# A change to a kernel

A Trainium2 kernel in Tile. Each change is traced through the code before it is run; then its result is given, and at the end why.

## The inputs

From the reference program:

~~~python
kernel_name = 'mk_metaformer_d4_conv_nhwc96_8481a1'
~~~

The reference program's inputs, by name, type and shape:

~~~text
x: float32 [4, 64, 64, 96]
L0_conv_ln_gamma: float32 [96]
L0_conv_ln_beta: float32 [96]
L0_conv_W_in: float32 [96, 4896]
L0_conv_b_in: float32 [4896]
L0_conv_W_out: float32 [96, 96]
L0_conv_b_out: float32 [96]
L0_ffn_W1: float32 [384, 96]
L0_ffn_b1: float32 [384]
L0_ffn_W2: float32 [96, 384]
L0_ffn_b2: float32 [96]
L1_conv_in_proj_w: float32 [384, 96]
L1_conv_conv_w: float32 [192, 1, 3, 3]
L1_conv_conv_b: float32 [192]
L1_conv_x_proj_weight: float32 [4, 38, 192]
L1_conv_dt_projs_weight: float32 [4, 192, 6]
L1_conv_dt_projs_bias: float32 [4, 192]
L1_conv_A_logs: float32 [768, 16]
L1_conv_Ds: float32 [768]
L1_conv_out_norm_w: float32 [192]
L1_conv_out_norm_b: float32 [192]
L1_conv_out_proj_w: float32 [96, 192]
L1_ffn_W1: float32 [384, 96]
L1_ffn_b1: float32 [384]
L1_ffn_W2: float32 [96, 384]
L1_ffn_b2: float32 [96]
L2_conv_in_proj_w: float32 [384, 96]
L2_conv_conv_w: float32 [192, 1, 3, 3]
L2_conv_conv_b: float32 [192]
L2_conv_x_proj_weight: float32 [4, 38, 192]
L2_conv_dt_projs_weight: float32 [4, 192, 6]
L2_conv_dt_projs_bias: float32 [4, 192]
L2_conv_A_logs: float32 [768, 16]
L2_conv_Ds: float32 [768]
L2_conv_out_norm_w: float32 [192]
L2_conv_out_norm_b: float32 [192]
L2_conv_out_proj_w: float32 [96, 192]
L2_ffn_W1: float32 [384, 96]
L2_ffn_b1: float32 [384]
L2_ffn_W2: float32 [96, 384]
L2_ffn_b2: float32 [96]
L3_conv_in_proj_w: float32 [384, 96]
L3_conv_conv_w: float32 [192, 1, 3, 3]
L3_conv_conv_b: float32 [192]
L3_conv_x_proj_w: float32 [4, 38, 192]
L3_conv_dt_w: float32 [4, 192, 6]
L3_conv_dt_b: float32 [4, 192]
L3_conv_A_logs: float32 [768, 16]
L3_conv_Ds: float32 [768]
L3_conv_ln_g: float32 [192]
L3_conv_ln_b: float32 [192]
L3_conv_out_proj_w: float32 [96, 192]
L3_ffn_W1: float32 [384, 96]
L3_ffn_b1: float32 [384]
L3_ffn_W2: float32 [96, 384]
L3_ffn_b2: float32 [96]
~~~

## The kernel

This version passes the check below. Parts that the changes do not touch are left out, as marked.

~~~python
from contextlib import ExitStack
import numpy as np
import concourse.bass as bass
import concourse.tile as tile
from concourse import mybir
from concourse._compat import with_exitstack
from concourse.masks import make_identity
F32 = mybir.dt.float32
F16 = mybir.dt.float16
BF16 = mybir.dt.bfloat16
F8 = mybir.dt.float8e5
AF = mybir.ActivationFunctionType
ALU = mybir.AluOpType
NB = 4
HW = 64
L = HW * HW
C = 96
NS = 16
DI = 192
R = 6
HID = 4 * C
T = 1024
MM = 512
G = MM // 128
NSTRIP = L // MM
SR = MM // HW
NSEG = L // T
PAD = HW + 2
CHUNKS = (((0, 0), (64, 1)), ((64, 0), (0, 1)), ((128, 0), (128, 1)))
NB3 = 96
NC2 = 2 * NS
XPW = NB3 + 2 * R
W_IN = 0
W_OUT = W_IN + 6 * 128
W_CW = W_OUT + 2 * C
W_CB = W_CW + 9 + 6
W_DTB = W_CB + 2
W_AL = W_DTB + 6
W_DS = W_AL + 6 * NS
W_LN = W_DS + 6
W_XP = W_LN + 4
W_SSM = W_XP + 6 * XPW
LG, LQ = C // 32, NS // 4
LT = LG * LQ
# ... lines 45 to 52 left out
F_N = F_B2 + C
class InOrder:
    def __init__(self, tc, engine):
        self.tc, self.engine, self.last = tc, engine, None
    def __getattr__(self, name):
        f = getattr(self.engine, name)
        def call(*a, **k):
            ins = f(*a, **k).ins
            if self.last is not None:
                self.tc.add_manual_dep(
                    ins,
                    self.last,
                    mybir.DependencyInfo(mybir.DependencyClass.NoSync, mybir.DependencyReason.DATA),
                    reason="in order",
                )
            self.last = ins.name
        return call
class Chain:
    def __init__(self, gen, need=False):
        self.gen, self.need, self.done = gen, need, False
@with_exitstack
def metaformer(ctx: ExitStack, tc: tile.TileContext, x, l0_ab, l0_rest, ssm, ffn, out):
    nc = tc.nc
    pe, act, dve, pool, sp = (
        InOrder(tc, e) for e in (nc.tensor, nc.scalar, nc.vector, nc.gpsimd, nc.sync)
    )
    pools = {
        n: ctx.enter_context(tc.tile_pool(name=f"sb{n}", bufs=n)) for n in (1, 2, 3, 4, 5, 6, 13)
    }
    dram = ctx.enter_context(tc.tile_pool(name="dram", bufs=6, space=bass.MemoryType.DRAM))
    pbc = ctx.enter_context(tc.tile_pool(name="pbc", bufs=2, space=bass.MemoryType.PSUM))
    def sb(bufs, tag, shape, dtype=F32):
        return pools[bufs].tile(shape, dtype, tag=tag, name=tag)
    def const(name, shape, dtype=F32):
        return pools[1].tile(shape, dtype, name=name)
    wides = []
    def wide():
        return wides[0].tile([128, T], F32, tag="bc", name="bc")
    banks = {"free": 2, "back": 0, "pool": pbc}
    def bank(name):
        banks["free"] -= 1
        return banks["pool"].tile([128, MM], F32, tag="ps", name=name)
    def release():
        banks["back"] += 1
    def settle():
        banks["free"] += banks["back"]
        banks["back"] = 0
    def pump(chain):
        if chain is None or chain.done:
            return False
        if callable(chain.need):
            if not chain.need():
                return False
        elif chain.need and banks["free"] < 1:
            return False
        try:
            chain.need = next(chain.gen)
        except StopIteration:
            chain.done = True
        return True
    def drain(chain, others=lambda: None, until=lambda: False):
        while chain is not None and not chain.done and not until():
            if not pump(chain):
                others()
            settle()
    ident = const("ident", [128, 128])
    make_identity(nc, ident)
    twice = const("twice", [128, 128])
    for k in range(2):
        p = slice(64 * k, 64 * k + 64)
        dve.tensor_copy(twice[p, 0:64], ident[p, p])
        dve.tensor_copy(twice[p, 64:128], ident[p, p])
    stacked = twice[:, 0:64]
    mod32 = sb(3, "h", [NB3, 32])
    dve.tensor_tensor(mod32, ident[0:NB3, 0:32], ident[0:NB3, 32:64], ALU.add)
    dve.tensor_tensor(mod32, mod32, ident[0:NB3, 64:96], ALU.add)
    sel = const("sel", [NB3, NS, 128], BF16)
    for n in range(NS):
        for k in range(2):
            at = NS * k + n
            dve.tensor_copy(
                sel[:, n, 64 * k : 64 * k + 64], mod32[:, at : at + 1].to_broadcast([NB3, 64])
            )
    fold = const("fold", [128, 32])
    dve.tensor_tensor(fold, ident[:, 0:32], ident[:, 32:64], ALU.add)
    dve.tensor_tensor(fold, fold, ident[:, 64:96], ALU.add)
    dve.tensor_tensor(fold, fold, ident[:, 96:128], ALU.add)
    ones = const("ones", [128, 1])
    pool.memset(ones, 1.0)
    minus = const("minus", [128, 1])
    pool.memset(minus, -1.0)
    small = {}
    for i, e in enumerate((1e-5, 1e-6)):
        small[e] = const(f"small{i}", [128, 1])
        pool.memset(small[e], e)
    ffw = []
    for layer in range(4):
# ... lines 150 to 160 left out
    class Norm:
        def __init__(self):
            t = sb(13, "norm", [128, 3, G])
            self.v, self.r, self.nm = (t[:, i, :] for i in range(3))
            self.known = False
        def measure(self, src, width, e):
            st = sb(5, "st", [128, G, 6])
            mv = sb(5, "mv", [128, G, 2])
            for g in range(G):
                dve.bn_stats(st[:, g, :], src[:, g, 0:width])
                if g % 2:
                    yield
# ... lines 173 to 175 left out
            act.activation(self.v, mv[:, :, 1], AF.Identity, bias=small[e])
            act.activation(self.nm, mv[:, :, 0], AF.Copy, scale=-1.0)
            pending.append(self)
        def settle(self):
            act.activation(self.r, self.r, AF.Exp, scale=-0.5)
            yield
            refine(self.r, self.v)
            pool.tensor_tensor(self.nm, self.nm, self.r, ALU.mult)
    pending = []
    def logarithms():
        for n in pending:
            act.activation(n.r, n.v, AF.Ln)
            n.known = True
        pending.clear()
    def refine(r, v):
        t = sb(5, "t", [128, G])
        pool.tensor_tensor(t, r, r, ALU.mult)
        pool.tensor_tensor(t, t, v, ALU.mult)
        pool.tensor_scalar(t, t, -0.5, 1.5, ALU.mult, ALU.add)
        pool.tensor_tensor(r, r, t, ALU.mult)
    def normalise(dst, src, width, r, nm):
        for g in range(G):
            act.activation(
                dst[:, g, 0:width],
                src[:, g, 0:width],
                AF.Identity,
                bias=nm[:, g : g + 1],
                scale=r[:, g : g + 1],
            )
    def transpose_strip(ps, src, lo, hi):
        for g in range(G):
            pe.transpose(ps[0 : hi - lo, 128 * g : 128 * g + 128], src[:, g, lo:hi], ident)
    def tokens(d, s):
        return d[s * MM : (s + 1) * MM, :].rearrange("(g p) c -> p g c", p=128)
    class Weights:
        def __init__(self, layer):
            self.layer, self.xp = layer, None
            self.w = sb(2, "w", [128, W_XP])
            sp.dma_start(out=self.w, in_=ssm[layer - 1, :, 0:W_XP])
        def derive(self):
            w = self.w
            self.decay = sb(2, "decay", [128, 6 * NS])
            act.activation(self.decay, w[:, W_AL:W_DS], AF.Exp)
            dve.tensor_scalar(self.decay, self.decay, -1.0, None, ALU.mult)
            skip = sb(2, "skip", [128, 3])
            dve.tensor_tensor(skip, w[:, W_DS : W_DS + 3], w[:, W_DS + 3 : W_DS + 6], ALU.add)
            self.skip = sb(2, "skipd", [128, 3, 64])
            for c in range(3):
                dve.tensor_scalar(self.skip[:, c, :], stacked, skip[:, c : c + 1], None, ALU.mult)
        def load_xp(self):
            if self.xp is None:
                self.xp = sb(1, "xp", [128, 6 * XPW])
                sp.dma_start(out=self.xp, in_=ssm[self.layer - 1, :, W_XP:W_SSM])
        def derive_taps(self, some):
            if 0 in some:
                self.lo = sb(1, "tap_lo", [128, 9, 128])
                self.hi = sb(1, "tap_hi", [128, 6, 128])
            for t in some:
                src, dst = (ident, self.lo[:, t, :]) if t < 9 else (twice, self.hi[:, t - 9, :])
                act.activation(dst, src, AF.Copy, scale=self.w[:, W_CW + t : W_CW + t + 1])
    weights = {}
    class Image:
        pass
    def join_orders(im, s, hold):
        yr, yc = hold["in"].pop(s)
        if s + 1 < NSTRIP:
            load_y(im, s + 1, hold)
        cols_a, part_c = hold["cols"]
        yt = sb(2, "yt", [128, G, DI])
        def join(ps, g):
            t0, r0 = 128 * g, SR * s + 2 * g
            o, hi = ps[:, g % 2, 0:128], ps[:, g % 2, 128:DI]
            pe.matmul(o, yr[:, t0 : t0 + 128], ident, start=True, stop=False)
            for r in range(2):
                v = cols_a.rearrange("p (c r) -> p r c", r=HW)[:, r0 + r, :]
                pe.matmul(o[64 * r : 64 * r + 64], v, ident, start=False, stop=True)
            yield
            pe.matmul(hi, yc[:, t0 : t0 + 128], ident[0:64, 0:64], start=True, stop=False)
            for r in range(2):
                for k in range(2):
                    p = slice(64 * k, 64 * k + 64)
                    v = part_c.rearrange("p (c r) -> p r c", r=HW)[p, r0 + r, :]
                    q = 64 * r + 32 * k
                    pe.matmul(
                        hi[q : q + 32], v, ident[p, p], start=False, stop=True, tile_position=(64 * k, q)
                    )
        for pair in range(2):
            ps = bank("y_t")[:, 0 : 2 * DI].rearrange("p (g c) -> p g c", g=2)
            yield from join(ps, 2 * pair)
            yield
            yield from join(ps, 2 * pair + 1)
            yield
            act.copy(yt[:, 2 * pair : 2 * pair + 2, :], ps)
            release()
            yield pair == 0
        yield
        norm = Norm()
        yield from norm.measure(yt, DI, 1e-5)
        hold["y", s] = yt, norm
    def mixer_out(im, layer, s, hold):
        w = weights[layer].w
        yt, norm = hold.pop(("y", s))
        zl, zh, xr = load_z(im, s)
        yield from norm.settle()
        yield
# ... lines 281 to 283 left out
        g = []
        for i, (a, b, z) in enumerate(((0, 128, zl), (128, 192, zh))):
            ps = bank("y_c")
            transpose_strip(ps, yt, a, b)
            yield
            v = sb(1, f"u{i}", [128, MM])
            m = b - a
            sc, bias = (w[0:m, W_LN + 2 * i + k : W_LN + 2 * i + k + 1] for k in range(2))
            act.activation(v[0:m], ps[0:m], AF.Identity, bias=bias, scale=sc)
            release()
            yield i == 0
            g.append(v)
# ... lines 296 to 300 left out
        yield True
        ps = bank("out_proj")
        for q in range(G):
            t = slice(128 * q, 128 * q + 128)
            o = ps[:, C * q : C * q + C]
            pe.matmul(o, g[0][:, t], w[:, W_OUT : W_OUT + C], start=True, stop=False)
            pe.matmul(o, g[1][0:64, t], w[0:64, W_OUT + C : W_OUT + 2 * C], start=False, stop=True)
            yield
        yield
        x1 = sb(2, "x1", [128, G, C])
        dve.tensor_tensor(x1, xr, ps[:, 0 : G * C].rearrange("p (g c) -> p g c", g=G), ALU.add)
        release()
        yield
        norm = Norm()
        yield from norm.measure(x1, C, 1e-5)
        hold["x", s] = x1, norm
    def load_x(im, s):
        xr = sb(2, "xr", [128, G, C])
        sp.dma_start(out=xr, in_=tokens(im.x, s))
        return xr
    def load_y(im, s, hold):
        t = slice(s * MM, (s + 1) * MM)
        yr, yc = sb(3, "pad0", [128, MM]), sb(3, "pad1", [64, MM])
        sp.dma_start(out=yc, in_=im.y[2, 0:64, t])
        sp.dma_start(out=yr[0:64], in_=im.y[0, 0:64, t])
        sp.dma_start(out=yr[64:128], in_=im.y[1, 0:64, t])
        hold["in"][s] = yr, yc
    def load_z(im, s):
        t = slice(s * MM, (s + 1) * MM)
        zl, zh = sb(2, "zl", [128, MM]), sb(2, "zh", [64, MM])
        sp.dma_start(out=zl, in_=im.z[0:128, t])
        sp.dma_start(out=zh, in_=im.z[128:DI, t])
        return zl, zh, load_x(im, s)
    def measure_x(im, s, hold):
        x1 = load_x(im, s)
        yield
        yield
        norm = Norm()
        yield from norm.measure(x1, C, 1e-5)
        hold["x", s] = x1, norm
    def feed_forward(im, layer, s, hold, dst):
        w1, w2, b = ffw[layer]
        x1, norm = hold.pop(("x", s))
# ... lines 344 to 348 left out
        yield True
        ps = bank("ff_xt")
        transpose_strip(ps, xh, 0, C)
        yield
# ... lines 353 to 355 left out
        dve.tensor_copy(xq, ps[0:C], saturate=False)
        release()
        yield True
        hq = sb(1, "hq", [128, 3, MM], F8)
        late = None
        for i in range(3):
            ps = bank("ff_h")
            pe.matmul(ps, w1[:, 128 * i : 128 * i + 128], xq, start=True, stop=True)
            if late is not None:
                pool.tensor_copy(hq[:, i - 1, :], late, saturate=False)
            yield
            h = sb(2, "ff_h", [128, MM], F16)
            act.copy(h, ps)
            release()
            late = sb(2, "ff_h2", [128, MM], F16)
            act.activation(late, h, AF.Relu, bias=b[:, i : i + 1])
# ... lines 372 to 374 left out
        yield True
        ps = bank("ff_y")
        for g in range(G):
            for i in range(3):
                pe.matmul(
                    ps[:, C * g : C * g + C],
                    hq[:, i, 128 * g : 128 * g + 128],
# ... lines 382 to 387 left out
        y = sb(1, "ff_y", [128, G, C], F16)
        act.copy(y, ps[:, 0 : G * C].rearrange("p (g c) -> p g c", g=G))
        release()
        yield
        pool.tensor_tensor(y, y, b[:, None, 3 : 3 + C].to_broadcast([128, G, C]), ALU.add)
# ... lines 393 to 396 left out
        yield
        sp.dma_start(out=tokens(dst, s), in_=x2)
        if layer < 3:
            yield
            norm = hold["norm", s] = Norm()
            yield from norm.measure(x2, C, 1e-6)
    def normalise_in(im, s, hold):
        xr = hold["in"].pop(s)
        if s + 1 < NSTRIP:
            hold["in"][s + 1] = load_x(im, s + 1)
        norm = hold.pop(("norm", s))
# ... lines 408 to 411 left out
        yield True
        ps = bank("in_xt")
        transpose_strip(ps, xh, 0, C)
        yield
        hold["xt"] = sb(1, "hq", [C, MM])
        act.copy(hold["xt"], ps[0:C])
        release()
    def project_in(im, layer, s, hold):
        w, xt = weights[layer].w, hold["xt"]
        pads = [sb(3, f"pad{i}", [128, SR + 2, PAD]) for i in range(2)]
        before = hold["pads"].get(s - 1)
        for i, p in enumerate(pads):
            pool.memset(p[:, :, 0:1], 0.0)
            pool.memset(p[:, :, PAD - 1 : PAD], 0.0)
            m = 128 if i == 0 else 64
            if s == 0:
                pool.memset(p[0:m, 0, :], 0.0)
            if s == NSTRIP - 1:
                pool.memset(p[0:m, SR + 1, :], 0.0)
        hold["pads"][s] = pads
        inner = slice(1, 1 + HW)
        for i, p in enumerate(pads):
            yield True
            ps = bank("in_proj")
            pe.matmul(ps, w[0:C, W_IN + 128 * i : W_IN + 128 * i + 128], xt, start=True, stop=True)
            yield
            v = ps.rearrange("p (h w) -> p h w", w=HW)
            m = 128 if i == 0 else 64
            act.copy(p[0:m, 1 : 1 + SR, inner], v[0:m])
            if i == 1:
                act.copy(p[64:128, 0:SR, inner], v[64:128])
            if before is not None:
                act.copy(before[i][0:m, SR + 1, inner], v[0:m, 0, :])
                act.copy(p[0:m, 0, inner], before[i][0:m, SR, inner])
            release()
        zs = []
        for i, m in ((0, 128), (1, 64)):
            yield True
            o = W_IN + 256 + 128 * i
            ps = bank("z")
            pe.matmul(ps[0:m], w[0:C, o : o + m], xt, start=True, stop=True)
            yield
            z = sb(2, "zl" if i == 0 else "zh", [m, MM])
            act.copy(z, ps[0:m])
            release()
            zs.append(z)
        hold["z"][s] = zs
    def take_in(im, layer, s, hold):
        yield from normalise_in(im, s, hold)
        yield
        yield from project_in(im, layer, s, hold)
    def gate_z(im, s, hold):
        if s < NSTRIP:
            for z in hold["z"][s]:
                act.activation(z, z, AF.Silu)
    def store_z(im, s, hold):
        if s < NSTRIP:
            t = slice(s * MM, (s + 1) * MM)
            for z, a in zip(hold["z"].pop(s), (0, 128)):
                sp.dma_start(out=im.z[a : a + z.shape[0], t], in_=z)
    def convolve(im, layer, s, hold):
        lo, hi = hold["pads"].pop(s)
        taps = weights[layer]
        w = taps.w
        raw = []
        groups = (
            [(taps.lo[:, t, :], lo[:, t // 3 : t // 3 + SR, t % 3 : t % 3 + HW]) for t in range(9)],
            [(taps.hi[:, t, :], hi[:, 0:SR, t : t + HW]) for t in range(3)]
            + [(taps.hi[0:64, 3 + t, :], hi[0:64, 2 : 2 + SR, t : t + HW]) for t in range(3)],
        )
        for i, group in enumerate(groups):
            ps = bank("conv")
            for at, (lhs, rhs) in enumerate(group):
                pe.matmul(ps, lhs, rhs, start=at == 0, stop=at == len(group) - 1)
                yield
            v = sb(1, f"u{i}", [128, MM])
            act.copy(v, ps)
            release()
            yield i == 0
            raw.append(v)
        for i, v in enumerate(raw):
            act.activation(v, v, AF.Silu, bias=w[:, W_CB + i : W_CB + i + 1])
        gate_z(im, s + 1, hold)
        yield
        yield
        store_z(im, s + 1, hold)
        t = slice(s * MM, (s + 1) * MM)
        cols_a, part_c = hold["cols"]
        sp.dma_start(out=im.u[0, 0:64, t], in_=raw[0][0:64])
        sp.dma_start(out=im.u[1, 0:64, t], in_=raw[0][64:128])
        sp.dma_start(out=im.u[2, 0:64, t], in_=raw[1][0:64])
        for p, src, dst, c0, nc_ in (
            (slice(0, 128), raw[0], cols_a, 0, HW),
            (slice(0, 64), raw[1], part_c, 0, HW // 2),
            (slice(64, 128), raw[1], part_c, HW // 2, HW // 2),
        ):
            pool.tensor_copy(
                dst[p].rearrange("p (c r) -> p r c", r=HW)[:, SR * s : SR * s + SR, :],
                src[p].rearrange("p (r c) -> p r c", c=HW)[:, :, c0 : c0 + nc_],
            )
            if p.start or p.stop == 128:
                yield
        if s == NSTRIP - 1:
            yield
            sp.dma_start(out=im.u[1, 64:128, :], in_=cols_a[0:64])
            sp.dma_start(out=im.u[0, 64:128, :], in_=cols_a[64:128])
            for k in range(2):
                sp.dma_start(
                    out=im.u[2, 64:128, k * L // 2 : (k + 1) * L // 2],
                    in_=part_c[64 * k : 64 * k + 64],
                )
    def between(im, layer, dst=None):
        hold = {"in": {}, "pads": {}, "z": {}}
        new = dram.tile([L, C], F32, tag="x", name="x") if dst is None else dst
        def columns():
            return sb(1, "cols_a", [128, L]), sb(1, "part_c", [128, L // 2])
        def first():
            if layer:
                cols_a, part_c = hold["cols"] = columns()
                sp.dma_start(out=cols_a[0:64], in_=im.y[1, 64:128, :])
                sp.dma_start(out=cols_a[64:128], in_=im.y[0, 64:128, :])
                for k in range(2):
                    sp.dma_start(
# ... lines 535 to 537 left out
                load_y(im, 0, hold)
            for _ in range(9 if layer else 3):
                yield
        yield [Chain(first())]
        done = {"y": 0, "x": 0, "end": 0}
        def joins():
            for s in range(NSTRIP):
                yield lambda: done["x"] > s - 2
                yield True
                yield from join_orders(im, s, hold)
                done["y"] += 1
        def mixers():
            for s in range(NSTRIP):
                yield lambda: done["end"] > s - 2 and (
                    layer == 0 or (done["y"] > s and hold["y", s][1].known)
                )
                if layer:
                    yield from mixer_out(im, layer, s, hold)
                else:
                    yield from measure_x(im, s, hold)
                done["x"] += 1
        def feeds():
            for s in range(NSTRIP):
                yield lambda: done["x"] > s and hold["x", s][1].known
                yield from feed_forward(im, layer, s, hold, new)
                done["end"] += 1
        yield [Chain(f()) for f in (feeds, mixers, joins)[: 3 if layer else 2]]
        if dst is not None:
            return
        def second():
            if layer + 1 not in weights:
                weights[layer + 1] = Weights(layer + 1)
                for _ in range(4):
                    yield
                weights[layer + 1].derive()
                for t in range(0, 15, 3):
                    yield
                    weights[layer + 1].derive_taps(range(t, t + 3))
            im.x = new
            im.u = dram.tile([3, 128, L], F32, tag="u", name="u")
            im.z = dram.tile([DI, L], F32, tag="z", name="z")
            hold["cols"] = columns()
            hold["in"][0] = load_x(im, 0)
            yield
            yield
        yield [Chain(second())]
        done = {"in": 0, "out": 0}
        def takes():
            for s in range(NSTRIP):
                yield lambda: done["out"] > s - 3
                yield from take_in(im, layer + 1, s, hold)
                done["in"] += 1
        def convolves():
            yield lambda: done["in"] > 0
            gate_z(im, 0, hold)
            yield
            yield
            store_z(im, 0, hold)
            for s in range(NSTRIP):
                yield lambda: done["in"] > min(s + 1, NSTRIP - 1)
                yield True
                yield from convolve(im, layer + 1, s, hold)
                done["out"] += 1
        yield [Chain(f()) for f in (convolves, takes)]
    class Job:
        def __init__(self, rounds, rate=1.4, patience=17):
            self.rounds, self.rate, self.credit = rounds, rate, 0.0
            self.patience, self.waited = patience, 0
            self.chains, self.done = [], False
        def step(self):
            self.credit = min(self.credit + self.rate, 3.0)
            while self.credit >= 1 and not self.done:
                self.credit -= 1
                while not self.done and all(c.done for c in self.chains):
                    if pending:
                        break
                    self.chains = next(self.rounds, None)
                    self.done = self.chains is None
                if self.done:
                    break
                if any([pump(c) for c in self.chains]) or not pending:
                    self.waited = 0
                    continue
                self.waited += 1
                if self.waited >= self.patience:
                    logarithms()
                    self.waited = 0
        def finish(self, eager=False):
            while not self.done:
                self.step()
                if eager and pending:
                    logarithms()
                settle()
    class Item:
        def __init__(self, im, layer, d, seg, chunk):
            self.im, self.layer, self.d, self.seg, self.chunk = im, layer, d, seg, chunk
            self.first, self.last = (seg == 0, seg == NSEG - 1) if d == 0 else (seg == NSEG - 1, seg == 0)
    class Segment:
        pass
    def load_segment(item):
        sg = Segment()
        t = slice(item.seg * T, (item.seg + 1) * T)
        sg.steps = False
        sg.us = [sb(4, "u", [128, T]) for _ in range(3)]
        for c in range(3):
            sp.dma_start(out=sg.us[c], in_=item.im.u[c, :, t])
        weights[item.layer].load_xp()
        sg.bs = sb(2, "bs", [NB3, T], BF16)
        sg.cs = dram.tile([NC2, T], F32, tag="cs", name="cs")
        return sg
    def prepare_segment(item, sg):
        xp = weights[item.layer].xp
        rows = sg.rows = sb(1, "rows", [128, T])
        for k in range(2):
            cols = slice(k * MM, (k + 1) * MM)
            ps = bank("x_proj")
            for c in range(3):
                o = (3 * item.d + c) * XPW
                pe.matmul(
                    ps[0:XPW], xp[:, o : o + XPW], sg.us[c][:, cols], start=c == 0, stop=c == 2
                )
                if c:
                    yield
            bs = sg.bs[:, cols]
            act.copy(rows[0:XPW, cols], ps[0:XPW])
            sg.steps = k == 1
            act.copy(bs[0:32], ps[0:32])
            yield
            rem = rows[64:96, cols]
            dve.tensor_tensor(rem, ps[0:32], bs[0:32], ALU.subtract)
            release()
            yield
            for p in (32, 64):
                act.copy(bs[p : p + 32], rem)
            yield k == 0
        sp.dma_start(out=sg.cs, in_=rows[NC2 : 2 * NC2])
        pool.tensor_tensor(sg.bs[64:96], rows[64:96], sg.bs[64:96], ALU.subtract)
    def prepare_chunk(item):
        w, sg = weights[item.layer].w, item.sg
        i = 3 * item.d + item.chunk
        bias = w[:, W_DTB + i : W_DTB + i + 1]
        f = w[NB3 : NB3 + 2 * R, W_IN + 128 * i : W_IN + 128 * (i + 1)]
        delta, du = sb(2, "delta", [128, T]), sb(2, "du", [128, T])
        for k in range(2):
            cols = slice(k * MM, (k + 1) * MM)
            ps = bank("dt_proj")
            pe.matmul(ps, f, sg.rows[NB3 : NB3 + 2 * R, cols], start=True, stop=True)
            yield
            act.activation(delta[:, cols], ps, AF.Identity, bias=bias)
            release()
            yield k == 0
        act.activation(delta, delta, AF.Softplus)
# ... lines 690 to 694 left out
    def next_segment(items):
        sg = load_segment(items[0])
        for i in items:
            i.sg = sg
        yield
        yield
        yield True
        yield from prepare_segment(items[0], sg)
    def scans(stages, jobs, pac):
        items = [
            Item(im, layer, d, seg if d == 0 else NSEG - 1 - seg, chunk)
            for im, layer in stages
            for d in range(2)
            for seg in range(NSEG)
            for chunk in range(3)
        ]
        at = lambda q: items[q] if 0 <= q < len(items) else None
        sg = load_segment(items[0])
        for i in items[:3]:
# ... lines 714 to 716 left out
        tiles = [(i, n) for i in items for n in range(NS)]
        last = len(tiles) - 1
        live = {}
        carries = {}
        per = 2 * NSEG * 3
        def start(i):
            if i.first:
                carries[i.chunk] = sb(2, f"carry{i.chunk}", [128, NS])
                pool.memset(carries[i.chunk], 0.0)
            i.carry = carries[i.chunk]
        def c_rows(k):
            i, n = tiles[k]
            c = live[k, "c"] = sb(6, "c", [128, T])
            for half in range(2):
                row = NS * half + n
                sp.dma_start(
                    out=c[64 * half : 64 * half + 64],
                    in_=i.sg.cs[row : row + 1, :].to_broadcast([64, T]),
                )
        def decays(k):
            i, n = tiles[k]
            da = live[k, "da"] = sb(3, "da", [128, T])
            at = (3 * i.d + i.chunk) * NS + n
            act.activation(da, i.delta, AF.Exp, scale=weights[i.layer].decay[:, at : at + 1])
        def b_rows(k):
            i, n = tiles[k]
            b = live[k, "b"] = wide()
            for half in range(2):
                cols = slice(half * MM, (half + 1) * MM)
                pe.matmul(
                    b[:, cols], sel[:, n, :], i.sg.bs[:, cols], start=True, stop=True
                )
        def scan(k, beside):
# ... lines 750 to 753 left out
            h = live[k, "h"] = sb(3, "h", [128, T])
            step = slice(None, None, -1 if i.d else 1)
            dve.tensor_tensor_scan(
                h[:, step],
# ... lines 758 to 763 left out
        def carry(k):
            i, n = tiles[k]
            if not i.last:
                end = 0 if i.d else T - 1
                act.copy(i.carry[:, n : n + 1], live[k, "h"][:, end : end + 1])
        def times_c(k):
            i, n = tiles[k]
            c = live[k, "c"]
            pool.tensor_tensor(c, live.pop((k, "h")), c, ALU.mult)
        def add_quarters(i, v, lhs, start, stop):
            for k in range(2):
                for j in range(2):
                    p = slice(64 * j, 64 * j + 64)
                    o = 64 * (j ^ k)
                    pe.matmul(
                        i.acc[o : o + 64, j * MM : (j + 1) * MM],
                        lhs[p],
                        v[p, k * MM : (k + 1) * MM],
                        start=start,
                        stop=stop,
                        tile_position=(64 * j, o),
                    )
        def accumulate(k):
            i, n = tiles[k]
            h = live.pop((k, "c"))
            if n == 0:
                i.acc = pac.tile([128, T], F32, tag="acc", name="acc")
                if i.d == 0:
                    add_quarters(i, i.sg.us[i.chunk], weights[i.layer].skip[:, i.chunk, :], True, False)
                else:
                    add_quarters(i, i.yf, stacked, True, False)
            add_quarters(i, h, stacked, False, n == NS - 1)
        def take(i):
            i.y = sb(2, "y", [128, T])
            act.copy(i.y, i.acc)
        def store(i):
            for j in range(2):
                for k in range(2):
                    o = 64 * (j ^ k)
                    t = i.seg * T + k * MM
                    sp.dma_start(
                        out=i.im.y[i.chunk, 64 * j : 64 * j + 64, t : t + MM],
                        in_=i.y[o : o + 64, j * MM : (j + 1) * MM],
                    )
# ... lines 808 to 815 left out
        def work():
            while working and working[0].done:
                working.pop(0)
            if working:
                working[0].step()
        for k in range(last + 5):
            q, n = divmod(k, NS)
            if k <= last:
                item = items[q]
                nxt = at(q + 1)
                if n == 0:
                    if q % per == 0:
                        item.im.y = dram.tile([3, 128, L], F32, tag="y", name="y")
                        working += jobs[q // per]
                    if item.chunk == 2:
                        drain(segment, work, lambda: nxt.sg.steps)
                    chain = Chain(prepare_chunk(nxt), True) if nxt is not None else None
                if item.chunk == 1 and n == 4 and at(q + 2) is not None:
                    if q % per == per - 2:
                        for job in jobs[q // per][:1]:
                            while not job.done:
                                work()
                                settle()
                    segment = Chain(next_segment(items[q + 2 : q + 5]))
                if n == 8 and nxt is not None:
                    start(nxt)
                if n == 8 and nxt is not None and nxt.d == 1:
                    nxt.yf = sb(2, "y", [128, T])
                    sp.dma_start(out=nxt.yf, in_=nxt.im.y[nxt.chunk, :, nxt.seg * T : (nxt.seg + 1) * T])
            def beside():
                pump(chain)
                pump(segment)
                if n == 13:
                    drain(chain, work)
                    if item.chunk == 2:
                        drain(segment, work)
                work()
            full = items[(k - 4) // NS] if k >= 4 and (k - 4) % NS == NS - 1 else None
            if full is not None:
                take(full)
# ... lines 856 to 876 left out
    def gated(images, job, pac):
        blocks = [sb(4, "u", [128, T]) for _ in range(4)] + [sb(2, "w", [128, T])]
        for i, v in enumerate(blocks):
            n = min(T, 3 * LT * 128 - i * T)
            sp.dma_start(out=v[0:C, 0:n], in_=l0_ab[:, i * T : i * T + n])
        rest = sb(1, "e", [128, T])
# ... lines 883 to 885 left out
        def block(kind, i):
            b = kind * LT + i
            return blocks[b // 8][0:C, b % 8 * 128 : b % 8 * 128 + 128]
        def col(i):
            return bias[:, i : i + 1]
        b_out = bias[:, L0_BO - L0_BIAS : L0_N - L0_BIAS]
        class Strip:
            pass
        def load(im, s):
            st = Strip()
            st.im, st.s = im, s
            st.xr = sb(2, "x1", [128, G, C])
            sp.dma_start(out=st.xr, in_=tokens(im.src, s))
            return st
        def prepare(st):
            norm, again = Norm(), Norm()
# ... lines 902 to 915 left out
            yield
            act.activation(again.r, again.r, AF.Exp, scale=-0.5)
            yield
            refine(again.r, again.v)
# ... lines 920 to 924 left out
            yield True
            ps = bank("l0_xt")
            transpose_strip(ps, xh, 0, C)
            yield
            at = 3 * LT + 2
            rows = sb(1, ("rows", "xp")[st.s % 2], [C, 2, MM])
            st.xn, st.gate = rows[:, 0, :], rows[:, 1, :]
            act.activation(
                st.xn, ps[0:C], AF.Identity, bias=col(at + 2)[0:C], scale=col(at + 1)[0:C]
            )
            release()
            yield True
            ps = bank("l0_gate")
            pe.matmul(ps[0:C], rest[0:C, L0_GATE : L0_GATE + C], st.xn, start=True, stop=True)
            yield
            act.activation(st.gate, ps[0:C], AF.Sigmoid, bias=col(at)[0:C])
            release()
            pair = [sb(2, t, [128, T]) for t in ("delta", "du", "y")]
            st.delta = [pair[0][:, 0:MM], pair[0][:, MM:T], pair[2][:, 0:MM]]
            st.du = [pair[1][:, 0:MM], pair[1][:, MM:T], pair[2][:, MM:T]]
            one = sb(6, "c", [128, T])
            for kind in range(2):
                yield True
                ps = bank("l0_dv")
                o = kind * C
                pe.matmul(ps[0:C], rest[0:C, o : o + C], st.xn, start=True, stop=True)
                yield
                b = col(3 * LT + kind)[0:C]
                if kind == 0:
                    act.activation(one[0:C, 0:MM], ps[0:C], AF.Identity, bias=b)
                else:
                    dve.scalar_tensor_tensor(
                        one[0:C, MM:T], ps[0:C], b, one[0:C, 0:MM], ALU.add, ALU.mult
                    )
                release()
            yield
            for dst, cols in ((st.delta, slice(0, MM)), (st.du, slice(MM, T))):
                for g in range(LG):
                    for q in range(4):
                        sp.dma_start(
                            out=dst[g][32 * q : 32 * q + 32], in_=one[32 * g : 32 * g + 32, cols]
                        )
        def finish(st):
            y = sb(6, "c", [C, MM])
            dve.tensor_tensor(y, st.gate, acc[0:C], ALU.mult)
            xr = sb(2, "yt", [128, G, C])
            sp.dma_start(out=xr, in_=tokens(st.im.src, st.s))
            yield
            for g in range(G):
                pool.tensor_tensor(xr[:, g, :], xr[:, g, :], b_out, ALU.add)
            yield True
            ps = bank("l0_out")
            for g in range(G):
                pe.matmul(
                    ps[:, C * g : C * g + C],
                    y[:, 128 * g : 128 * g + 128],
# ... lines 981 to 987 left out
            )
            release()
            yield
            sp.dma_start(out=tokens(st.im.x, st.s), in_=xr)
        acc = pac.tile([128, MM], F32, tag="sum", name="sum")
        strips = [(im, s) for im in images for s in range(NSTRIP)]
        st = load(*strips[0])
        drain(Chain(prepare(st)))
        ahead = ending = None
        def project(t):
            st, i = t["st"], t["i"]
            t["ab"] = wide()
            for kind in range(2):
                pe.matmul(
                    t["ab"][:, kind * MM : (kind + 1) * MM], block(kind, i), st.xn, start=True, stop=True
                )
        def recur(t):
            st, i, ab = t["st"], t["i"], t["ab"]
            g = i // LQ
            da = sb(3, "da", [128, T])[:, 0:MM]
            dve.scalar_tensor_tensor(da, ab[:, 0:MM], col(i), st.delta[g], ALU.add, ALU.mult)
            db = ab[:, MM:T]
            dve.scalar_tensor_tensor(db, db, col(LT + i), st.du[g], ALU.add, ALU.mult)
            h = t["h"] = sb(3, "h", [128, T])[:, 0:MM]
            dve.tensor_tensor_scan(
                h, da, db, initial=st.carry[:, i : i + 1], op0=ALU.mult, op1=ALU.add
            )
        def project_c(t):
            t["c"] = pac.tile([128, MM], F32, tag="c", name="c")
            pe.matmul(t["c"], block(2, t["i"]), t["st"].xn, start=True, stop=True)
        def times_c(t):
            st, i, h = t["st"], t["i"], t["h"]
            act.copy(st.carry[:, i : i + 1], h[:, MM - 1 : MM])
            c = sb(6, "c", [128, T])[:, 0:MM]
            act.activation(c, t["c"], AF.Identity, bias=col(2 * LT + i))
            pool.tensor_tensor(c, h, c, ALU.mult)
            t["h"] = c
        def accumulate(three):
            for t in three:
                g, q = divmod(t["i"], LQ)
                pe.matmul(
                    acc[32 * g : 32 * g + 32],
                    fold,
                    t["h"],
                    start=q == 0,
                    stop=q == LQ - 1,
                    tile_position=(0, 32 * g),
                )
        order = [LQ * g + q for q in range(LQ) for g in range(LG)]
        tiles = [(im, s, i) for im, s in strips for i in order]
        made = {}
        current, coming, carry = None, st, None
        def make(k):
            nonlocal current, coming, ahead, carry
            if k >= len(tiles):
                return
            im, s, i = tiles[k]
            if i == 0:
                drain(ahead, help_job)
                current = coming
                if s == 0:
                    carry = sb(2, "l0_carry", [128, LT])
                    pool.memset(carry, 0.0)
                    im.x = dram.tile([L, C], F32, tag="x", name="x")
                current.carry = carry
                ahead = None
                if k // LT + 1 < len(strips):
                    coming = load(*strips[k // LT + 1])
                    ahead = Chain(prepare(coming))
            made[k] = {"st": current, "i": i}
            project(made[k])
        def help_job():
            if job is not None and not job.done:
                job.step()
        make(0)
        for k in range(len(tiles) + 2):
            make(k + 1)
            if k < len(tiles):
                recur(made[k])
            if 0 <= k - 1 < len(tiles):
                project_c(made[k - 1])
                times_c(made[k - 1])
            if k > LG and (k - 2) % LG == LG - 1:
                three = [made.pop(j) for j in range(k - 1 - LG, k - 1)]
                accumulate(three)
# ... lines 1073 to 1075 left out
            for c in (ending, ahead, ahead, ahead):
                if c is not None:
                    pump(c)
            if k >= NSTRIP * LT and job is not None:
                job.step()
            settle()
# ... lines 1082 to 1084 left out
    images = [Image() for _ in range(NB)]
    for i, im in enumerate(images):
        im.src = x[i * L : (i + 1) * L, :]
        im.dst = out[i * L : (i + 1) * L, :]
    with tc.tile_pool(name="pbig", bufs=2, space=bass.MemoryType.PSUM) as wides_pool:
        wides.append(wides_pool)
        with tc.tile_pool(name="pl0", bufs=1, space=bass.MemoryType.PSUM) as pl0:
            gated(images, Job(between(images[0], 0), 2.6, patience=1), pl0)
        stages = [(im, layer) for layer in range(1, 4) for im in images]
        jobs = []
        for at in range(len(stages)):
            jobs.append([])
            if at + 1 < len(stages):
                im, layer = stages[at + 1]
                jobs[-1].append(Job(between(im, layer - 1), 1.6))
            for im in {10: images[:2], 11: images[2:3]}.get(at, ()):
                jobs[-1].append(Job(between(im, 3, im.dst), 2.6))
        with tc.tile_pool(name="pac", bufs=1, space=bass.MemoryType.PSUM) as pac:
            scans(stages, jobs, pac)
    with tc.tile_pool(name="pend", bufs=6, space=bass.MemoryType.PSUM) as pend:
        banks.update(free=6, back=0, pool=pend)
# ... lines 1106 to 1108 left out
    def tiles(v):
        v = v.reshape(*v.shape[:-2], LG, 32, LQ, 4)
        n = v.ndim
        v = v.transpose(*range(n - 4), n - 4, n - 2, n - 1, n - 3)
        return v.reshape(*v.shape[:-4], LT, 128)
# ... lines 1114 to 1125 left out
def _chunks(v):
    v = v.reshape(2, 2, DI, -1)
    v = [np.concatenate([v[:, o, c : c + 64] for c, o in halves], 1) for halves in CHUNKS]
    return np.stack(v, 1).transpose(2, 0, 1, 3)
def _scan(in_w, conv_w, conv_b, xp_w, dt_w, dt_b, A_logs, Ds, ln_w, ln_b, out_w):
    w = np.zeros((128, W_SSM), np.float32)
    twice = np.r_[128:DI, 128:DI]
# ... lines 1133 to 1153 left out
    taps = conv_w.reshape(DI, 9)
# ... lines 1155 to 1164 left out
def _ffn(W1, b1, W2, b2):
    w = np.zeros((128, F_N), np.float32)
    w[:C, :HID] = W1.T
    w[:, F_W2:F_B1] = W2.T.reshape(3, 128, C).transpose(1, 0, 2).reshape(128, -1)
    w[:, F_B1:F_B2] = b1.reshape(3, 128).T
    w[:, F_B2:F_N] = b2
    return w
# ... lines 1172 to 1179 left out
def kernel(**inputs):
# ... lines 1181 to 1196 left out
    args = [nc.dram_tensor(n, a.shape, mybir.dt.from_np(a.dtype), kind="ExternalInput").ap() for n, a in arrays.items()]
    args.append(nc.dram_tensor("out_0", (NB * L, C), F32, kind="ExternalOutput").ap())
# ... lines 1199 to 1203 left out
~~~

## The check

Each version is built for the chip and then run in the instruction-level simulator with its race detector on. The run must end, and the outputs must be finite and agree with the reference within bounds. A version can fail by a data race, a semaphore race, a deadlock, NaN or inf, wrong values, a read of memory that it has not written, or a refusal by the build. The simulator fills memory that was never written with NaN and refuses most reads of bytes that still belong to an earlier tile. Tile gives a tile its slot at its first write; tiles of one tag take their slots in the order in which the code first writes them, while other ready work may be reordered; a deadlock over slots is found when the kernel is built.

## Change 1, to the kernel above

~~~diff
--- before.py
+++ after.py
@@ -228,11 +228,11 @@
                 sp.dma_start(out=self.xp, in_=ssm[self.layer - 1, :, W_XP:W_SSM])
         def derive_taps(self, some):
             if 0 in some:
-                self.lo = sb(1, "tap_lo", [128, 9, 128])
-                self.hi = sb(1, "tap_hi", [128, 6, 128])
+                self.taps = sb(1, "taps", [128, 15, 64])
             for t in some:
-                src, dst = (ident, self.lo[:, t, :]) if t < 9 else (twice, self.hi[:, t - 9, :])
-                act.activation(dst, src, AF.Copy, scale=self.w[:, W_CW + t : W_CW + t + 1])
+                act.activation(
+                    self.taps[:, t, :], stacked, AF.Copy, scale=self.w[:, W_CW + t : W_CW + t + 1]
+                )
     weights = {}
     class Image:
         pass
@@ -471,22 +471,50 @@
                 sp.dma_start(out=im.z[a : a + z.shape[0], t], in_=z)
     def convolve(im, layer, s, hold):
         lo, hi = hold["pads"].pop(s)
-        taps = weights[layer]
-        w = taps.w
+        w, taps = weights[layer].w, weights[layer].taps
         raw = []
-        groups = (
-            [(taps.lo[:, t, :], lo[:, t // 3 : t // 3 + SR, t % 3 : t % 3 + HW]) for t in range(9)],
-            [(taps.hi[:, t, :], hi[:, 0:SR, t : t + HW]) for t in range(3)]
-            + [(taps.hi[0:64, 3 + t, :], hi[0:64, 2 : 2 + SR, t : t + HW]) for t in range(3)],
-        )
-        for i, group in enumerate(groups):
-            ps = bank("conv")
-            for at, (lhs, rhs) in enumerate(group):
-                pe.matmul(ps, lhs, rhs, start=at == 0, stop=at == len(group) - 1)
-                yield
+        half = MM // 2
+        def rows(k, first):
+            return slice(first + SR // 2 * k, first + SR // 2 * (k + 1))
+        def tap_lo(ps, t):
+            for k in range(2):
+                for j in range(2):
+                    p = slice(64 * j, 64 * j + 64)
+                    pe.matmul(
+                        ps[j][64 * k : 64 * k + 64, 0:half],
+                        taps[p, t, :],
+                        lo[p, rows(k, t // 3), t % 3 : t % 3 + HW],
+                        start=t == 0,
+                        stop=t == 8,
+                        tile_position=(64 * j, 64 * k),
+                    )
+        def tap_hi(ps, t):
+            m, first = (128, 0) if t < 3 else (64, 2)
+            for k in range(2):
+                pe.matmul(
+                    ps[0][64 * k : 64 * k + 64, 0:half],
+                    taps[0:m, 9 + t, :],
+                    hi[0:m, rows(k, first), t % 3 : t % 3 + HW],
+                    start=t == 0,
+                    stop=t == 5,
+                    tile_position=(0, 64 * k),
+                )
+        for i, (tap, n) in enumerate(((tap_lo, 9), (tap_hi, 6))):
+            ps = [bank("conv") for _ in range(2 - i)]
+            for t in range(n):
+                tap(ps, t)
+                if t % 2:
+                    yield
+            yield
             v = sb(1, f"u{i}", [128, MM])
-            act.copy(v, ps)
-            release()
+            for j in range(2):
+                for k in range(2):
+                    act.copy(
+                        v[64 * j : 64 * j + 64, half * k : half * (k + 1)],
+                        ps[j if i == 0 else 0][64 * k : 64 * k + 64, 0:half],
+                    )
+            for _ in ps:
+                release()
             yield i == 0
             raw.append(v)
         for i, v in enumerate(raw):
@@ -594,8 +622,7 @@
             yield
             store_z(im, 0, hold)
             for s in range(NSTRIP):
-                yield lambda: done["in"] > min(s + 1, NSTRIP - 1)
-                yield True
+                yield lambda: done["in"] > min(s + 1, NSTRIP - 1) and banks["free"] > 1
                 yield from convolve(im, layer + 1, s, hold)
                 done["out"] += 1
         yield [Chain(f()) for f in (convolves, takes)]
~~~

### Trace

1. The diff, hunk by hunk.
- Hunk 1, `derive_taps`: tags `tap_lo` [128,9,128] and `tap_hi` [128,6,128] become one tag `taps` [128,15,64] in the one-slot pool; every tap is now `stacked` scaled by weight column `W_CW + t`.
- Hunk 2, `convolve`: `tap_lo` issues four 64×64 tiled matmuls per tap into two `ps` banks; `tap_hi` issues two per tap into one bank; outputs cover columns 0:256; four `act.copy` per group fill `u0` and `u1`; one `release()` per bank.
- Hunk 3, `convolves`: `yield True` goes; the gate gains `banks["free"] > 1`.

2. Contents of `taps`. `twice[p, 0:64]` is copied from `ident[p, p]` for both halves, so `stacked[q, c]` is 1 where c = q mod 64. Then `taps[q, t, c]` is w[q, W_CW+t] at c = q mod 64. `second()` calls `derive_taps(range(t, t + 3))` for t = 0, 3, …, 12, which writes all 15 taps over all 128 partitions. The tile is created under `if 0 in some`, and `second()` ends a round before `convolves` starts. No reader of `.lo` or `.hi` is left in the printed lines. The tag shrinks from 7680 to 3840 bytes per partition.

3. Row indices. SR = 8, half = 256, and a pad is [128, 10, 66]. `rows(k, first)` is first+4k to first+4k+4. For t = 0: rows 0:4 and 4:8. For t = 4: rows 1:5 and 5:9, columns 1:65. For t = 8: rows 2:6 and 6:10, columns 2:66. The old slice `t // 3 : t // 3 + SR` is exactly the union of the two halves. Each moving operand has 4 × 64 = 256 elements, matching `0:half`. In `tap_hi`, t < 3 reads `hi[0:128]` rows 0:8, and `project_in` writes `p[64:128, 0:SR, inner]`. For t ≥ 3 it reads `hi[0:64]` rows 2:10; row 9 comes from `before[i][0:m, SR + 1, inner]` or the memset at the last strip. The bytes read equal the old set.

4. Values of group 0. `taps[p, t, :]` with p = 64j:64j+64 is a 64×64 diagonal of w[64j+c]. Output partition 64k+c of `ps[j]` is channel 64j+c for pixels 256k to 256k+255. The copy sends `ps[j][64k:64k+64, 0:half]` to `v[64j:64j+64, 256k:256(k+1)]`, so v[q, pixel] is channel q, as the old diagonal from `ident` gave.

5. Values of group 1. The old stationary `twice`·w gave out[c] = w[c mod 64]·x[c mod 64] + w[64 + c mod 64]·x[64 + c mod 64], the same in both partition halves. The new [128, 64] stationary yields that sum once, on 64 partitions per k. The copies read `ps[0]` for both j, so `v[0:64]` and `v[64:128]` receive the same data and all 128 × 512 elements are written. `9 + t` for t = 3..5 is 12..14, the old `hi[0:64, 3 + t, :]`; `t % 3` is 0..2. The later Silu with `bias=w[:, W_CB + i : …]` sees the layout it saw before.

6. Do two open groups in one bank clear each other's bits? In `ps[j]`, k = 0 writes partitions 0–63 and k = 1 writes 64–127, both with `start=t == 0`. The Trainium skill, "PSUM — Partial Sum Buffer", states that a first matmul clears the bits of its bank only in the quadrants it writes, and that groups in different quadrants are independent. k = 0 clears quadrants 0–1, k = 1 clears 2–3. Each group gets its start at t = 0 and its stop at t = 8 (or 5). Sums survive.

7. Do different row tiles write one bank? That page warns of a collision for two row tiles of one tiling mode in one bank × quadrant. In `tap_lo` row position 64j goes to `ps[j]`: bank `ps[0]` sees only row 0, bank `ps[1]` only row 64. In `tap_hi` all writes use row position 0; K drops from 128 to 64 at t = 3, still starting at partition 0, so these overlap in array rows. Group 1 reuses a slot of group 0 as a new tile, which is given only after its two copies have read the old one.

8. Operand legality. The Trainium skill, "TensorE: Matmul & The Clock Gate", states that the tile row must match the operands' start partition and the column the output's start. `tile_position=(64 * j, 64 * k)` matches `taps[p]`, `lo[p]` and `ps[j][64 * k : …]`; `(0, 64 * k)` matches `taps[0:m]`, `hi[0:m]`. Outputs are fp32, 1024 bytes per partition, inside a 2 KiB bank. The copies are ScalarE, PSUM to SBUF, 64 partitions starting at 0 or 64 on each side, with partitions taken from dim 0. Columns 256:512 of the banks are never written and never read.

9. Bank count. `banks["free"]` starts at 2 and `pbc` has `bufs=2`. `pump` evaluates the lambda and calls `next` in the same step, and with `yield True` removed that `next` runs into `ps = [bank("conv") …]`: free goes 2 → 0 with no other chain between. `s` in the lambda is read while the generator is parked on it. The removed `yield True` waited for one free bank; the new gate replaces it with two. After the copies, `back` = 2 and `yield i == 0` yields True for i = 0, so group 1 waits for `settle()` and then takes one bank: 2 → 1. Two takes are matched by two releases, then one by one.

10. Slot order. Both banks are first written at t = 0, k = 0 (j = 0, then 1). With free = 2, every earlier `ps` tile has been released, and each printed `release()` follows the last reader in trace order. `InOrder` chains each engine in trace order, so every slot wait points backward. No cycle forms over `ps`. The single `taps` slot is written at the same point where `tap_lo` and `tap_hi` were, after all of the previous layer's convolves, which finish under `while not job.done` in their own stage or, for `images[0]` at layer 1, in the job given to `gated`.

11. Can the trace starve? While convolve holds two banks, `chain`, `segment` and `takes` block on `banks["free"] < 1`. `drain(chain, work)` calls `work` when the pump fails, which steps the job, and convolve's inner yields are None until it releases; `settle()` follows. When `convolves` waits for two banks in `scans`, a holder is `takes`, `chain` or `segment`. In the `while not job.done` loop, reached at chunk 1, n = 4, `chain` and `segment` are not pumped. `segment` was drained at n = 13 of the previous chunk 2. `chain` was made at n = 0 and could hold a `dt_proj` bank: pump at n = 0 takes it, n = 1 releases, n = 2 takes, n = 3 releases, if neither pump was blocked. A blocked pump shifts this by one trip: `chain` then holds a bank at n = 4, free stays at most 1, and an unfinished job would spin for ever on the new gate.

12. Is the job unfinished there? A stage is 24 × 16 = 384 trips; q = 22, n = 4 is trip 356, giving about 570 credits at rate 1.6. A convolve now has about 13 resumptions plus its tail, against about 21 before, and each credit pumps all chains. The job has likely ended, though waits for two banks cost credits. Lines 856 to 876, which call `beside` and `settle`, are left out, so the timing cannot be fixed.

13. Weighing. Values, indices, written bytes, accumulation flags and tile positions all close. The riskiest new access is the pair of row tiles in `tap_lo`, closed by `ps[j][64 * k : 64 * k + 64, 0:half]`, which gives each row tile its own bank. The one open risk is the trace-time hang of step 11, possible but needing both an unfinished job and a shifted `chain`; the printed lines do not force it. The forecast is a pass.

Verdict before the run: it passes the check (chance of passing: 77 in 100).

### Result

The version passed the check. It also gave the right result on a Trainium2 chip.

## Why change 1 passed

A near version failed with a data race:

~~~text
PsumBankConflict: PSUM bank conflict (core 0): PE WRITE(conv_6197) and the earlier PE WRITE(conv_6197) both use PSUM bank 0, partitions 64-95, and nothing orders them: the earlier instruction is PE instruction #1353 and engine PE is only synchronized with PE instructions through #1345. PSUM collision: two Tensor Engine matmuls from different row tiles (stationary operands at SBUF partitions 64 and 0, tiling mode 64x64) write the same PSUM bank quadrant (partitions 64-127 and 64-127) without ordering. The PE array runs different row tiles of one tiling mode concurrently; on trn2 this is NRT error 1004 (PSUM_COLLISION) at 4 or more fp32 columns per matmul and silently wrong sums at 1-2 columns [cut]
~~~

From that version to this one (the hunks that bear on the fault; 2 others are left out):

~~~diff
--- before.py
+++ after.py
@@ -480,12 +480,12 @@
             for k in range(2):
                 for j in range(2):
-                    p, o = slice(64 * j, 64 * j + 64), 64 * (j ^ k)
+                    p = slice(64 * j, 64 * j + 64)
                     pe.matmul(
-                        ps[o : o + 64, half * k : half * (k + 1)],
+                        ps[j][64 * k : 64 * k + 64, 0:half],
                         taps[p, t, :],
                         lo[p, rows(k, t // 3), t % 3 : t % 3 + HW],
                         start=t == 0,
                         stop=t == 8,
-                        tile_position=(64 * j, o),
+                        tile_position=(64 * j, 64 * k),
                     )
         def tap_hi(ps, t):
@@ -501,5 +501,5 @@
                 )
         for i, (tap, n) in enumerate(((tap_lo, 9), (tap_hi, 6))):
-            ps = bank("conv")
+            ps = [bank("conv") for _ in range(2 - i)]
             for t in range(n):
                 tap(ps, t)
@@ -627,6 +623,5 @@
             store_z(im, 0, hold)
             for s in range(NSTRIP):
-                yield lambda: done["in"] > min(s + 1, NSTRIP - 1)
-                yield True
+                yield lambda: done["in"] > min(s + 1, NSTRIP - 1) and banks["free"] > 1
                 yield from convolve(im, layer + 1, s, hold)
                 done["out"] += 1
~~~

The place most at risk is `tap_lo`, which issues four 64×64 tiled matmuls per tap from two row positions, `64 * j`. The Trainium skill, "PSUM — Partial Sum Buffer", gives the rule: TensorE writes from different row tiles of one tiling mode into one bank × quadrant collide, and queue order does not separate them. The message states the same rule.

The output `ps[j][64 * k : 64 * k + 64, 0:half]` picks the bank by j, and `ps = [bank("conv") for _ in range(2 - i)]` supplies two live tiles. Each bank therefore sees one row tile. The gate `banks["free"] > 1` holds the strip back until both of the 2 banks are free.

The near version wrote one tile at `o = 64 * (j ^ k)`. Partitions 64–127 were written by j = 1, k = 0 (row 64, columns 0:256) and next by j = 0, k = 1 (row 0, columns 256:512). That is likely the pair in the message: both `conv_6197`, stationary operands at 64 and 0. Disjoint columns did not help. Both also carried `start=t == 0` in the same quadrants, which by that page clears the first group's bits (the message does not report this).

`add_quarters` keeps `j ^ k` safely because its columns `j * MM : (j + 1) * MM` put each row tile in its own bank.

The trace in hindsight. Step 7 decided it: "bank `ps[0]` sees only row 0, bank `ps[1]` only row 64", the property the near version lacked. Step 6 closed the accumulation bits.

Step 12 is false in one count: "about 13 resumptions plus its tail". The two groups yield 6 and 5 times, 11 in all; with the tail of 4 that is 15, against 17 + 4 = 21 before.

The trip numbers of step 11 assume one `beside` call per trip, which lies in left-out lines, and "has likely ended" in step 12 was a guess. The build finished, so the trace-time spin did not occur. The runs also settle the drop from 128 to 64 rows in `tap_hi` for this version.

To carry over. When a matmul is split into tiles with different row values in `tile_position`, list the bank and 32-partition quadrant of each output and check that no two row tiles of one tiling mode share one without ordering; different columns of one bank do not separate them. If that takes a second PSUM tile, check that the code's own count of free banks is tested for two before both are taken.
